# A change to a kernel

A Trainium2 kernel in raw Bass. Each change is traced through the code before it is run; then its result is given, and at the end why.

## The inputs

From the reference program:

~~~python
kernel_name = 'mk_adj_preln_d1_adj_256_38f256'
_drawn_inputs = setup_inputs
def setup_inputs(seed: int = 0):
    np.random.seed(seed)
    _w = jnp.asarray
    def _rec_inputs():
        import jax
        import jax.numpy as jnp
        _gk = jax.random.key(seed)
        x = -0.0005207 + 1.001 * jax.random.normal(jax.random.fold_in(_gk, 1), (8192, 256), jnp.float32)
        _w = (1.0 + jnp.arange(8192, dtype=jnp.float32)) ** -0.5
        _w = _w / _w.mean()
        _pij = jnp.clip(0.000488281 * _w[:, None] * _w[None, :], 0.0, 1.0)
        _a = jax.random.uniform(jax.random.fold_in(_gk, 2), (8192, 8192)) < _pij
        _a = jnp.logical_or(_a, jnp.eye(8192, dtype=bool))
        _af = _a.astype(jnp.float32)
        adj = _af
        return x, adj
    x, adj = _rec_inputs()
    def _L0_gnn_setup():
        import jax, jax.numpy as jnp
        import numpy as np
        N = 8192
        F = 256
        NEG_INF = -9000000000000000.0
        ALPHA = 0.2
        THRESH = 1e-06
        key = jax.random.key(seed)
        k1, k2, k3, k4 = jax.random.split(key, 4)
        x = jax.random.normal(k1, (N, F), jnp.float32)
        h0 = jax.random.normal(k2, (N, F), jnp.float32)
        limit = float(np.sqrt(6.0 / (2 * F + 1)) * 1.414)
        a = jax.random.uniform(k3, (2 * F, 1), jnp.float32, -limit, limit)
        temp = jnp.zeros((5,), jnp.float32)
        adj = jax.random.bernoulli(k4, 0.005, (N, N)).astype(jnp.float32)
        adj = jnp.maximum(adj, jnp.eye(N, dtype=jnp.float32))
        return {'x': x, 'h0': h0, 'a': a, 'temp': temp, 'adj': adj, 'l': 1}
    _L0_gnn_all = _L0_gnn_setup()
    _L0_gnn_in = {k: v for k, v in _L0_gnn_all.items() if k in ('h0', 'a', 'temp', )}
    del _L0_gnn_all
    return {
        "x": x,
        "adj": adj,
        "L0_gnn_h0": _L0_gnn_in["h0"],
        "L0_gnn_a": _L0_gnn_in["a"],
        "L0_gnn_temp": _L0_gnn_in["temp"],
    }
def setup_inputs(seed=0):
    import zlib
    import numpy as np
    out = dict(_drawn_inputs(seed))
    spreads = {'L0_gnn_temp': (0.0, 0.8)}
    factors = {}
    for name, (base, spread) in spreads.items():
        noise = np.random.default_rng([zlib.crc32(name.encode()), seed]).standard_normal(out[name].shape)
        drawn = base * np.exp(spread * noise) if base else spread * noise
        out[name] = jnp.asarray(drawn.astype(out[name].dtype))
    for name, factor in factors.items():
        out[name] = (out[name] * factor).astype(out[name].dtype)
    return out
~~~

## The kernel

This version passes the check below. Parts that the changes do not touch are left out, as marked.

~~~python
import concourse.bass as bass
from concourse import mybir
from contextlib import ExitStack
fp32 = mybir.dt.float32
i32 = mybir.dt.int32
bf16 = mybir.dt.bfloat16
ALU = mybir.AluOpType
ACT = mybir.ActivationFunctionType
AX = mybir.AxisListType
def adj_preln_kernel(nc, x, adj, h0, a, temp, out):
    N, F = x.shape
    P = 128
    NT = N // P
    AUG = F + 8
    COL_F2, COL_F1 = F, F + 1
    GT = 8
    HALF = N // 2
    NG = NT // GT
# ... lines 19 to 22 left out
    KR = 16
# ... lines 24 to 26 left out
    RING = 4
    FW = 512
    NB = N // FW
# ... lines 30 to 33 left out
    NEG = 9.0e15
    ALPHA = 0.2
    THRESH = 1e-6
    EPS = 1e-5
    ctx = ExitStack()
    with ctx:
        def sb(name, shape, dt=fp32):
            return ctx.enter_context(nc.sbuf_tensor(name, shape, dt))
        def pb(name, shape, dt=fp32):
            return ctx.enter_context(nc.psum_tensor(name, shape, dt))
        def sem(name):
            return ctx.enter_context(nc.semaphore(name))
        haug_d = nc.dram_tensor("haug_d", (N, AUG), fp32).ap()
        feat_d = nc.dram_tensor("feat_d", (N, F), fp32).ap()
        f2_d = nc.dram_tensor("f2_d", (NT, P), fp32).ap()
        pt_d = nc.dram_tensor("pt_d", (NT, P, N), fp32).ap()
        ident = sb("ident", [P, P])
        zeros = sb("zeros", [P, P])
        a_row = sb("a_row", [P, 2 * F])
        temp_b = sb("temp_b", [P, 5])
        coe = sb("coe", [P, 5])
        one_m = sb("one_m", [P, 5])
        one_c0 = sb("one_c0", [P, 2])
        F1 = sb("F1", [P, NT])
        F2 = sb("F2", [P, NT])
        INVZ = sb("INVZ", [P, NT])
        ROWS = sb("ROWS", [P, NT])
# ... lines 61 to 65 left out
        SW = sb("SW", [P, NT])
        SELF = sb("SELF", [P, NT])
        SELF2 = sb("SELF2", [P, NT])
        SSELF = sb("SSELF", [P, NT])
        DROP = sb("DROP", [P, NT])
        SDG = sb("SDG", [P, 2, P], bf16)
        PLACE = sb("PLACE", [P, 2 * FW - P], bf16)
        OFFS = sb("OFFS", [1, NT], i32)
        ZQ = sb("ZQ", [P, NT, 2])
        CTL = sb("CTL", [1, NT, 2], i32)
        ARR = sb("ARR", [1, NT], i32)
        kcc = sb("kcc", [1, 2])
        FLG = sb("FLG", [1, NT])
        LIST = sb("LIST", [1, NT], i32)
        COUNT = sb("COUNT", [1, 1], i32)
        R = sb("R", [P, 6 * CW + 2 * CB * AUG + AUG])
        W2 = sb("W2", [P, 2, N])
        X = R[:, 0:2 * GT * F].rearrange("p (u b f) -> p u b f", u=2, b=GT)
        HO = 2 * GT * F
        H = R[:, HO:HO + 2 * GT * AUG].rearrange("p (u b f) -> p u b f", u=2, b=GT)
        SC = R[:, 0:2 * CW].rearrange("p (u c) -> p u c", u=2)
        PC = R[:, 2 * CW:4 * CW].rearrange("p (u c) -> p u c", u=2)
        PT = R[:, 4 * CW:6 * CW].rearrange("p (u c) -> p u c", u=2)
        HB = R[:, 6 * CW:6 * CW + 2 * CB * AUG].rearrange("p (u b f) -> p u b f", u=2, b=CB)
        FB = R[:, 6 * CW:6 * CW + 2 * CB * F].rearrange("p (u b f) -> p u b f", u=2, b=CB)
# ... lines 91 to 102 left out
        SG = sb("SG", [P, 2, N], bf16)
        FOLD = sb("FOLD", [P, NB, P], bf16)
# ... lines 105 to 110 left out
        ABOVE = sb("ABOVE", [P, 1])
        DEG = sb("DEG", [P, 2, 2])
# ... lines 113 to 125 left out
        DG = sb("DG", [P, 2, KR, P])
# ... lines 127 to 149 left out
        XHO = sb("XHO", [P, 3, 2, F])
        XTS, H0S, OTS = (XHO[:, i] for i in range(3))
        KB = XHO[:, 0:2].rearrange("p a b f -> p a (b f)")
        COLS = XHO[:, 2].rearrange("p a f -> p (a f)")[:, 0:FW // 2].bitcast(bf16)
# ... lines 154 to 161 left out
        back = sb("back", [1, NT])
        ONE_R = sb("ONE_R", [1, NT])
# ... lines 164 to 171 stand in the diff
        Qc = sb("Qc", [P, 2 * CP])
        T0 = sb("T0", [P, F])
        XT, H0T, OT, FT, T2 = XTS[:, 0], H0S[:, 0], OTS[:, 0], FTS[:, 0], FTS[:, 1]
        TP = [pb(f"TP{u}", [P, CW]) for u in range(2)]
        ACCS = [pb(f"ACC{u}", [P, 2 * F])[:, 0:F] for u in range(2)]
        ACC = ACCS[0]
        MISC = pb("MISC", [P, 4 * P])
        MOV = pb("MOV", [P, 4 * P])
        SUMS, SPR = TP[0][:, FW:FW + 2 * KC], TP[1][:, FW:FW + K + 2]
        SPW = MISC[:, 0:K]
        KP = [TP[u][:, 0:FW] for u in range(2)]
        class Steps:
            def __init__(self, eng, s, base, per):
                self.eng, self.s, self.base, self.per, self.k = eng, s, base, per, 0
            def mark(self, ins):
                self.k += 1
                ins.then_inc(self.s, 1)
            def need(self):
                self.eng.wait_ge(self.s, self.base + self.k)
            def __call__(self, ins):
                self.mark(ins)
                self.need()
            def end(self):
                assert self.k == self.per, self.k
        consts_loaded = sem("consts_loaded")
        ident_made = sem("ident_made")
        exp_made = sem("exp_made")
        x_loaded = [sem(f"x_loaded{u}") for u in range(2)]
        x_free = [sem(f"x_free{u}") for u in range(2)]
        var_ready = sem("var_ready")
        sqrt_made = sem("sqrt_made")
        norm_ready = sem("norm_ready")
        h_made = sem("h_made")
        h_done = [sem(f"h_done{u}") for u in range(2)]
        h_stored = [sem(f"h_stored{u}") for u in range(2)]
        h_free = [sem(f"h_free{u}") for u in range(2)]
# ... lines 208 to 220 stand in the diff
            @block.sync
            def _(sp):
# ... lines 223 to 238 stand in the diff
                nc.gpsimd.memset(H[:, :, :, F + 2:AUG], 0.0).then_inc(pads_set, 1)
                nc.gpsimd.memset(R[:, HO + 2 * GT * AUG:], 0.0)
                nc.gpsimd.memset(ONES_K[:], 1.0)
                nc.gpsimd.memset(ABOVE[:], -2.0 ** -27)
                nc.gpsimd.iota(KB[:, 0], pattern=[[1, FW]], base=-FW // 2, channel_multiplier=0, allow_small_or_imprecise_dtypes=True)
# ... lines 244 to 256 left out
                nc.gpsimd.iota(OFFS[:].rearrange("one (g s) -> one g s", s=FW // P), pattern=[[0, NT * P // FW], [-P, FW // P]], base=FW - P, channel_multiplier=0).then_inc(tri_set, 1)
                pool.wait_ge(tri_set, 1)
# ... lines 259 to 262 left out
                nc.gpsimd.memset(ident[:], 0.0).then_inc(ident_made, 1)
                pool.wait_ge(ident_made, 1)
                nc.gpsimd.affine_select(out=ident[:], in_=ident[:], compare_op=ALU.not_equal, fill=1.0, base=0,
                                        pattern=[[-1, P]], channel_multiplier=1).then_inc(ident_made, 1)
                for u in range(2):
                    pool.sem_inc(h_free[u], 1)
                with pool.Fori(0, NG // 2) as q:
                    for u in range(2):
                        pool.wait_ge(h_done[u], q + 1)
                        pool.dma_start(haug_g[bass.ds(2 * q + u, 1)].rearrange("g p b f -> (g p) b f"), H[:, u]).then_inc(h_stored[u], 16)
                    for u in range(2):
                        pool.wait_ge(h_stored[u], 16 * q + 16)
                        pool.sem_inc(h_free[u], 1)
            @block.scalar
            def _(act):
                act.wait_ge(consts_loaded, 32)
# ... lines 279 to 361 stand in the diff
            step(nc.vector.tensor_scalar(t, hrow, coef, None, ALU.mult))
# ... lines 363 to 374 stand in the diff
        ctl_ready = sem("ctl_ready")
        edges_ready = sem("edges_ready")
# ... lines 377 to 395 left out
        def turns(eng, body, head, stop, last, between=None):
# ... lines 397 to 400 left out
            with eng.Fori(head // 2, stop // 2) as q:
                for u in range(2):
                    body(2 * q + u, q, u, lambda l: True)
            for t in range(stop, last):
# ... lines 405 to 413 stand in the diff
            return eng.value_load(CTL[0:1, bass.ds(t, 1), 1:2].rearrange("a b c -> a (b c)"), min_val=16, max_val=16 * KS1 * NT)
        def gather_slots(pool, t, g, ids, table, w, arrived):
            slots = slots_of(pool, t)
            def one(k):
                with pool.If(slots > k + 1):
# ... lines 419 to 434 stand in the diff
                                    in_offset=bass.IndirectOffsetOnAxis(ap=idt, axis=0),
                                    bounds_check=N - 1, oob_is_err=False).then_inc(arrived, 16)
        def each_slot(eng, t, do):
            slots = slots_of(eng, t)
# ... lines 439 to 454 stand in the diff
            act.drain().then_inc(done, 1)
        def products(pe, t, u, g, rw, done):
# ... lines 457 to 464 stand in the diff
                def body(t, q, u, live):
                    if live(2):
                        ts, qs, us = earlier(t, q, u, 2)
                        at_least(sp, feat_made, ts - 1)
                        sp.dma_start(HTS[:, us], haug_d[bass.ds(ts * P, P), :]).then_inc(own_h_loaded[us], 16)
                    if live(4):
                        ts, qs, us = earlier(t, q, u, 4)
                        sp.wait_ge(feat_made, ts + 1)
                        sp.dma_start(feat_d[bass.ds(ts * P, P), :], FTS[:, us]).then_inc(feat_kept[us], 16)
                    if live(-4):
# ... lines 475 to 495 stand in the diff
                                         accum_out=msm[:, u, 2:3]).then_inc(w_made, 1)
                    act.wait_ge(w_made, t + 1)
                    nc.scalar.activation(WQ[:], WS[:, u], ACT.Square, accum_out=msm[:, u, 3:4])
                    nc.scalar.copy(SW[:, bass.ds(t, 1)], WS[:, u, K:K + 1]).then_inc(sums_ready, 1)
                    diagonals(act, t, u, WS[:, u], diag_ready)
                    nc.scalar.copy(WGT[:, bass.ds(t, 1)].rearrange("p a k -> p (a k)"), WS[:, u, 0:KR])
                    nc.scalar.copy(IDX[:, bass.ds(t, 1)].rearrange("p a k -> p (a k)"), IDS[:, u])
                    nc.scalar.copy(JT[:, bass.ds(t, 1)], IDT[:, u:u + 1])
                    act.wait_ge(sums_ready, t + 1)
                    nc.scalar.copy(ZQ[:, bass.ds(t, 1)].rearrange("p a k -> p (a k)"), msm[:, u, 2:4]).then_inc(lists_kept, 1)
# ... lines 506 to 519 stand in the diff
                        weights(2 * q + u, q, u)
            @block.gpsimd
            def _(pool):
# ... lines 523 to 527 left out
                    pool.sem_inc(tail_begun, 1)
                    gather_tail(pool, G[:, u], IDT[:, u:u + 1], haug_d, AUG, gathered[u])
# ... lines 530 to 547 stand in the diff
                        pe.wait_ge(parts_ready, tb + 1)
# ... lines 549 to 555 stand in the diff
                        pe.wait_ge(diag_ready, tb + 1)
                        pe.wait_ge(rw_ready, tb + 1)
                        products(pe, tb, ub, G[:, ub], RW[:, ub], prod_ready)
                    if live(0):
                        pe.wait_ge(counts_ready, t + 1)
# ... lines 561 to 574 stand in the diff
                IOTAK = IOTAE[:, 0:K]
                ts, tt, stt = nc.vector.tensor_scalar, nc.vector.tensor_tensor, nc.vector.scalar_tensor_tensor
                mx, swap = nc.vector.max, nc.vector.match_replace
                def body(t, q, u, live):
# ... lines 579 to 581 left out
                    kk = K if isinstance(t, int) and t < HEAD else KL
# ... lines 583 to 586 left out
                    col = bass.ds(t, 1)
                    cb, cc = bass.ds(tb, 1), bass.ds(tc, 1)
                    deg, want, empty, n, neq, base, n_all, D, pre, left, end = (cnt[:, i:i + 1] for i in range(11))
# ... lines 590 to 592 left out
                    if on:
                        dve.wait_ge(folded, t + 1)
                        tt(deg, DEG[:, u, 0:1], DEG[:, u, 1:2], ALU.add).then_inc(deg_taken, 1)
                    if on_b:
                        dve.wait_ge(gathered[ub], arrival_of(dve, tb))
                        ts(M24[:], IOTAK, kb, G[:, ub, KR, COL_F2:COL_F2 + 1], ALU.is_equal, ALU.mult)
                        tt(U[:], G[:, ub, 0:KR, COL_F2], MASKD[:, ub], ALU.mult).then_inc(parts_ready, 1)
                    if on:
# ... lines 601 to 604 left out
                        swap(KB[:, 0], FOUND[:, 0:8], KP[u], EMPTY).then_inc(keys_taken[u], 1)
                        dve.wait_ge(keys_taken[u], q + 1)
# ... lines 607 to 707 left out
                    if on_c:
                        C_.need()
                        tt(FTS[:, uc], T0[:], FTS[:, uc], ALU.subtract).then_inc(feat_made, 1)
                    if on:
# ... lines 712 to 724 left out
                        ts(RC[:], NEGD[:], n_all, 0.0, ALU.add, ALU.max).then_inc(counts_ready, 1)
# ... lines 726 to 741 left out
                        stt(RE[:, u], IOTAE[:], end, AGE[:], ALU.is_lt, ALU.mult).then_inc(edges_ready, 1)
# ... lines 743 to 748 left out
                        A_.mark(ts(ROWE[:, col], SPR[:, K:K + 1], 0.0, None, ALU.add))
                        A_.need()
                        A_(stt(JNKV[:], IOTAK, ke, SPR[:, 0:K], ALU.is_equal, ALU.mult, accum_out=VE[:]))
                        ts(IDT[:, u:u + 1], VE[:], OUT, None, ALU.add).then_inc(tail_ready, 1)
                        ts(RT[:, u], IOTA1[:], ROWE[:, col], None, ALU.is_equal)
                        A_.end()
                    if on_b:
                        B_.end()
                    if on_c:
# ... lines 758 to 766 stand in the diff
                for r in range(1, NT // RING):
                    step(tt(lkey[:, 1, RING * r:RING * r + RING], lkey[:, 1, RING * r:RING * r + RING],
                            lkey[:, 1, RING * (r - 1):RING * r], ALU.add))
                nc.vector.tensor_copy(ARR[:], lkey[:, 1])
                step(stt(lkey[:, 0], FLG[:], 0.0, ONE_R[:], ALU.is_gt, ALU.mult, accum_out=ksm[:, 3:4]))
                nc.vector.tensor_copy(COUNT[:], ksm[:, 3:4])
                step(tt(lkey[:, 1], lkey[:, 0], back[:], ALU.mult))
# ... lines 774 to 814 left out
        with nc.Block() as block:
# ... lines 816 to 830 left out
            def _(act):
                act.wait_ge(f2b_loaded, 16)
                act.sem_inc(a_free, 1)
                def body(n):
                    d = tile_of(act, n)
                    with act.Fori(0, CP) as c2:
                        for u in range(2):
                            act.wait_ge(sc_free[u], n * CP + c2 + 1)
                            act.wait_ge(f2b_loaded, 16)
                            nc.scalar.activation(SC[:, u], F2B[:, bass.ds((2 * c2 + u) * CW, CW)], ACT.Identity,
                                                 bias=F1[:, bass.ds(d, 1)]).then_inc(sc_ready[u], 1)
                    act.wait_ge(max_ready, n + 1)
                    with act.Fori(0, CP) as c2:
                        for u in range(2):
                            act.wait_ge(tp_done[u], n * CP + c2 + 1)
                            act.wait_ge(f2b_loaded, 16)
                            nc.scalar.activation(PC[:, u], A[:, bass.ds((2 * c2 + u) * CW, CW)], ACT.Exp,
                                                 bias=dsm[:, 1:2], accum_out=Zc[:, bass.ds(2 * c2 + u, 1)]).then_inc(pc_ready[u], 1)
                            act.wait_ge(pc_ready[u], n * CP + c2 + 1)
                            nc.scalar.activation(SC[:, u], PC[:, u], ACT.Square,
                                                 accum_out=Qc[:, bass.ds(2 * c2 + u, 1)]).then_inc(sq_done[u], 1)
# ... lines 852 to 918 left out
            def _(pe):
# ... lines 920 to 922 left out
                def body(n):
                    pe.wait_ge(acc_free, n + 1)
                    nc.tensor.matmul(ACC, zeros[:], a_row[:, 0:F], start=True, stop=False)
                    with pe.Fori(0, CP) as c2:
                        for u in range(2):
                            cc = n * CP + c2
                            pe.wait_ge(pc_ready[u], cc + 1)
                            for b in range(CB):
                                ins = nc.tensor.transpose(TP[u][:, b * P:(b + 1) * P], PC[:, u, b * P:(b + 1) * P], ident[:])
# ... lines 932 to 934 left out
                            for b in range(CB):
                                ins = nc.tensor.matmul(ACC, PT[:, u, b * P:(b + 1) * P], HB[:, u, b, 0:F], start=False, stop=False)
# ... lines 937 to 939 left out
        def out_steps(step, acc, xr, fr, h0r, invz, rows, s, t, o, products=None):
# ... lines 941 to 950 left out
        coefs_made = sem("coefs_made")
# ... lines 952 to 958 left out
        S0A, S1A = SELF, SELF2
# ... lines 960 to 969 left out
        with nc.Block() as block:
            @block.sync
            def _(sp):
                def body(t, r, v, live):
                    if live(0):
                        sp.wait_ge(out_made, t - 3 + RING)
# ... lines 976 to 978 left out
                    if live(3):
                        ts_, rs, vs = ring_earlier(t, r, v, 3)
                        sp.wait_ge(out_made, ts_ + 1 + RING)
                        sp.dma_start(out[bass.ds(ts_ * P, P), :], OR[:, vs]).then_inc(out_kept[vs], 16)
                ring_turns(sp, body, 1, 3)
                for v in range(RING):
                    sp.wait_ge(out_kept[v], 16 * (NT // RING))
            @block.scalar
            def _(act):
                def body(t, r, v, live):
                    act.wait_ge(staged, t + 1)
                    act.wait_ge(prod2_ready, t - 1 + RING)
# ... lines 991 to 1000 left out
            def _(pe):
                def body(t, r, v, live):
                    pe.wait_ge(diag2_ready, t + 1)
                    pe.wait_ge(out_made, t - 1 + RING)
                    pe.wait_ge(gathered2[v], pe.value_load(ARR[0:1, bass.ds(t, 1)], min_val=16, max_val=16 * KS1 * NT))
                    products(pe, t, v % 2, RINGS[v], RWR[:, v], prod2_ready)
                pe.sem_inc(prod2_ready, RING)
# ... lines 1008 to 1020 stand in the diff
                    nc.vector.tensor_copy(IDR[:, v], IDX[:, bass.ds(t, 1)].rearrange("p a k -> p (a k)"))
                    nc.vector.tensor_copy(IDT[:, v:v + 1], JT[:, bass.ds(t, 1)])
                    nc.vector.tensor_copy(WSR[:, v], WGT[:, bass.ds(t, 1)].rearrange("p a k -> p (a k)")).then_inc(staged, 1)
                def finish(t, r, v):
                    step = Steps(dve, s4_step, t * 2, 2)
                    dve.wait_ge(t2_loaded[v], 48 * r + 48)
                    step(nc.vector.scalar_tensor_tensor(TR[:, v % 2], FR[:, v], S0A[:, bass.ds(t, 1)], XR[:, v], ALU.mult, ALU.add))
                    step.mark(nc.vector.scalar_tensor_tensor(TR[:, v % 2], H0R[:, v], one_c0[:, 1:2], TR[:, v % 2], ALU.mult, ALU.add))
                    at_least(dve, out_kept[v], 16 * r)
                    dve.wait_ge(prod2_ready, t + 1 + RING)
                    step.need()
                    nc.vector.scalar_tensor_tensor(OR[:, v], ACCS[v % 2], S1A[:, bass.ds(t, 1)], TR[:, v % 2], ALU.mult, ALU.add).then_inc(out_made, 1)
                    step.end()
# ... lines 1034 to 1039 stand in the diff
                ring_turns(dve, body, 1, 3)
        p2_loaded = [sem(f"p2_loaded{u}") for u in range(2)]
        p2_used = [sem(f"p2_used{u}") for u in range(2)]
# ... lines 1043 to 1049 left out
        with nc.Block() as block:
# ... lines 1051 to 1065 left out
            def _(pe):
                for u in range(2):
                    pe.sem_inc(p2_used[u], 1)
                def body(n):
                    pe.wait_ge(acc2_free, n + 1)
                    nc.tensor.matmul(ACC, zeros[:], a_row[:, 0:F], start=True, stop=False)
                    with pe.Fori(0, CP) as c2:
                        for u in range(2):
                            cc = n * CP + c2
                            pe.wait_ge(p2_loaded[u], 32 * cc + 32)
                            for b in range(CB):
                                ins = nc.tensor.matmul(ACC, PT[:, u, b * P:(b + 1) * P], FB[:, u, b], start=False, stop=False)
                            ins.then_inc(p2_used[u], 1)
                    nc.tensor.matmul(ACC, zeros[:], a_row[:, 0:F], start=False, stop=True).then_inc(acc2_ready, 1)
# ... lines 1080 to 1125 left out
~~~

## The check

Each version is built for the chip and then run in the instruction-level simulator with its race detector on. The run must end, and the outputs must be finite and agree with the reference within bounds. A version can fail by a data race, a semaphore race, a deadlock, NaN or inf, wrong values, a read of memory that it has not written, or a refusal by the build. The simulator fills memory that was never written with NaN and refuses most reads of bytes that still belong to an earlier tile.

## Change 1, to the kernel above

~~~diff
--- before.py
+++ after.py
@@ -164,8 +164,8 @@
         lkey = sb("lkey", [1, 3, NT])
         st = sb("st", [P, GT, 6])
         mv = sb("mv", [P, 5, GT])
-        sm = sb("sm", [P, 6, GT])
-        jnk = SG[:].rearrange("p u w -> p (u w)")[:, 0:2 * GT * F].rearrange("p (b f) -> p b f", f=F)
+        sm = sb("sm", [P, 2, 6, GT])
+        jnk = DG[:].rearrange("p u k e -> p (u k e)").rearrange("p (b f) -> p b f", f=F)
         f2t = sb("f2t", [NT, P])
         dsm = sb("dsm", [P, 16])
         Zc = sb("Zc", [P, 2 * CP])
@@ -208,13 +208,43 @@
         pads_set = sem("pads_set")
         prep_step = sem("prep_step")
         self_step = sem("self_step")
-        f2_all = sem("f2_all")
         f2_turned = sem("f2_turned")
         f2_copied = sem("f2_copied")
         f2_stored = sem("f2_stored")
         adj_loaded = [[sem(f"adj_loaded{u}{h}") for h in range(2)] for u in range(2)]
         diag_loaded = sem("diag_loaded")
         tri_set = sem("tri_set")
+        fold_set = sem("fold_set")
+        drop_set = sem("drop_set")
+        sg_ready = [[sem(f"sg_ready{u}{h}") for h in range(2)] for u in range(2)]
+        folded = sem("folded")
+        self_ready = sem("self_ready")
+        keys_taken = [sem(f"keys_taken{u}") for u in range(2)]
+        def half(h):
+            return slice(h * HALF, (h + 1) * HALF)
+        def at_least(eng, s, v):
+            if not (isinstance(v, int) and v <= 0):
+                eng.wait_ge(s, v)
+        def load_adj(sp, t, u, h):
+            sp.dma_start(W2[:, u, half(h)], adj[t * P:(t + 1) * P, half(h)]).then_inc(adj_loaded[u][h], 16)
+        def signs(act, t, q, u, h):
+            act.wait_ge(adj_loaded[u][h], 16 * q + 16)
+            nc.scalar.activation(SG[:, u, half(h)], W2[:, u, half(h)], ACT.Sign, scale=2.0 ** 100,
+                                 bias=ABOVE[:], accum_out=DEG[:, u, h:h + 1]).then_inc(sg_ready[u][h], 1)
+            if h == 0:
+                nc.scalar.mul(SDG[:, u], ident[:], DROP[:, bass.ds(t, 1)]).then_inc(self_ready, 1)
+        def fold(pe, t, q, u, b0, b1):
+            if b0 == 0:
+                at_least(pe, keys_taken[u], q)
+                nc.tensor.matmul(KP[u], FOLD[:, 0], COLS[:], start=True, stop=False)
+            for b in range(b0, b1):
+                if b % (NB // 2) == 0:
+                    pe.wait_ge(sg_ready[u][b // (NB // 2)], q + 1)
+                nc.tensor.matmul(KP[u], FOLD[:, b], SG[:, u, b * FW:(b + 1) * FW], start=False, stop=False)
+            if b1 == NB:
+                off = pe.value_load(OFFS[0:1, bass.ds(t, 1)], min_val=0, max_val=FW - P)
+                pe.wait_ge(self_ready, t + 1)
+                nc.tensor.matmul(KP[u], SDG[:, u], PLACE[:, bass.ds(off, FW)], start=False, stop=True).then_inc(folded, 1)
         x_g = x.rearrange("(g b p) f -> g p b f", b=GT, p=P)
         haug_g = haug_d.rearrange("(g b p) f -> g p b f", b=GT, p=P)
         with nc.Block() as block:
@@ -223,16 +253,16 @@
                 sp.dma_start(SELF[:], adj.rearrange("a b -> (a b)")[0:N * N:N + 1].rearrange("(t p) -> p t", p=P), allow_slow_non_contiguous=True).then_inc(diag_loaded, 16)
                 sp.dma_start(a_row[:], a.rearrange("f one -> one f").broadcast_to([P, 2 * F])).then_inc(consts_loaded, 16)
                 sp.dma_start(temp_b[:], temp.rearrange("(one k) -> one k", one=1).broadcast_to([P, 5])).then_inc(consts_loaded, 16)
-                with sp.Fori(0, NG // 2) as q:
-                    for u in range(2):
-                        sp.wait_ge(x_free[u], q + 1)
-                        sp.dma_start(X[:, u], x_g[bass.ds(2 * q + u, 1)].rearrange("g p b f -> (g p) b f")).then_inc(x_loaded[u], 16)
+                for g in range(NG):
+                    sp.wait_ge(x_free[g % 2], g // 2 + 1)
+                    sp.dma_start(X[:, g % 2], x_g[g]).then_inc(x_loaded[g % 2], 16)
+                    if g in (3, 4, 5):
+                        load_adj(sp, (g - 3) // 2, (g - 3) // 2, (g - 3) % 2)
+                load_adj(sp, 1, 1, 1)
                 for u in range(2):
                     for h in range(2):
-                        sp.dma_start(W2[:, u, h * HALF:(h + 1) * HALF], adj[u * P:(u + 1) * P, h * HALF:(h + 1) * HALF]).then_inc(adj_loaded[u][h], 16)
-                sp.wait_ge(f2_copied, 1)
-                sp.dma_start(f2_d, f2t[:]).then_inc(f2_stored, 16)
-                sp.wait_ge(f2_stored, 16)
+                        sp.wait_ge(sg_ready[u][h], 1)
+                        load_adj(sp, 2 + u, u, h)
             @block.gpsimd
             def _(pool):
                 nc.gpsimd.memset(zeros[:], 0.0)
@@ -279,83 +309,102 @@
                 nc.scalar.activation(coe[:], temp_b[:], ACT.Exp, scale=-1.0).then_inc(exp_made, 1)
                 for u in range(2):
                     act.sem_inc(x_free[u], 1)
-                with act.Fori(0, NG // 2) as q:
-                    for u in range(2):
-                        act.wait_ge(var_ready, 2 * q + u + 1)
-                        nc.scalar.activation(sm[:, 1], sm[:, 0], ACT.Sqrt).then_inc(sqrt_made, 1)
-                        act.wait_ge(norm_ready, 2 * q + u + 1)
-                        act.wait_ge(h_free[u], q + 1)
-                        for b in range(GT):
-                            ins = nc.scalar.activation(H[:, u, b, 0:F], X[:, u, b], ACT.Relu,
-                                                       bias=sm[:, 5, b:b + 1], scale=sm[:, 4, b:b + 1])
-                        ins.then_inc(h_made, 1)
-                        act.drain().then_inc(x_free[u], 1)
-                act.wait_ge(f2_turned, 1)
-                nc.scalar.copy(f2t[:], MISC[0:NT, 0:P]).then_inc(f2_copied, 1)
+                for g in range(NG):
+                    u = g % 2
+                    act.wait_ge(var_ready, g + 1)
+                    nc.scalar.activation(sm[:, u, 1], sm[:, u, 0], ACT.Sqrt).then_inc(sqrt_made, 1)
+                    act.wait_ge(norm_ready, g + 1)
+                    act.wait_ge(h_free[u], g // 2 + 1)
+                    for b in range(GT):
+                        ins = nc.scalar.activation(H[:, u, b, 0:F], X[:, u, b], ACT.Relu,
+                                                   bias=sm[:, u, 5, b:b + 1], scale=sm[:, u, 4, b:b + 1])
+                    ins.then_inc(h_made, 1)
+                    act.drain().then_inc(x_free[u], 1)
+                    if g == 4:
+                        act.wait_ge(tri_set, 1)
+                        act.wait_ge(drop_set, 1)
+                    if g >= 4:
+                        signs(act, (g - 4) // 2, 0, (g - 4) // 2, g % 2)
             @block.tensor
             def _(pe):
                 pe.wait_ge(ident_made, 2)
-                pe.wait_ge(f2_all, 1)
-                nc.tensor.transpose(MISC[0:NT, 0:P], F2[:], ident[:]).then_inc(f2_turned, 1)
+                pe.wait_ge(tri_set, 1)
+                pe.wait_ge(fold_set, 1)
+                fold(pe, 0, 0, 0, 0, NB)
+                fold(pe, 1, 0, 1, 0, NB // 2)
             @block.vector
             def _(dve):
-                PER = 9
+                step = Steps(dve, prep_step, 0, 4 + 9 * NG)
+                def stats(g):
+                    u = g % 2
+                    dve.wait_ge(x_loaded[u], 16 * (g // 2) + 16)
+                    for b in range(GT):
+                        ins = nc.vector.bn_stats(st[:, b, :], X[:, u, b])
+                    step(ins)
+                    nc.vector.tensor_tensor(mv[:, 0], st[:, :, 1], st[:, :, 4], ALU.add)
+                    nc.vector.tensor_tensor(mv[:, 1], st[:, :, 1], st[:, :, 4], ALU.subtract)
+                    step(nc.vector.tensor_tensor(mv[:, 2], st[:, :, 2], st[:, :, 5], ALU.add))
+                    nc.vector.tensor_tensor(mv[:, 3], mv[:, 1], mv[:, 1], ALU.mult)
+                    step(nc.vector.tensor_scalar(mv[:, 4], mv[:, 2], 1.0 / F, EPS, ALU.mult, ALU.add))
+                    nc.vector.scalar_tensor_tensor(sm[:, u, 0], mv[:, 3], 0.25, mv[:, 4], ALU.mult,
+                                                   ALU.add).then_inc(var_ready, 1)
+                def norm(g):
+                    u = g % 2
+                    dve.wait_ge(sqrt_made, g + 1)
+                    step(nc.vector.reciprocal(sm[:, u, 2], sm[:, u, 1]))
+                    step(nc.vector.tensor_tensor(sm[:, u, 3], sm[:, u, 2], sm[:, u, 0], ALU.mult))
+                    step(nc.vector.tensor_tensor(sm[:, u, 2], sm[:, u, 3], sm[:, u, 1], ALU.add))
+                    step(nc.vector.reciprocal(sm[:, u, 3], sm[:, u, 2]))
+                    step(nc.vector.tensor_scalar_mul(sm[:, u, 4], sm[:, u, 3], 2.0))
+                    nc.vector.scalar_tensor_tensor(sm[:, u, 5], mv[:, 0], -0.5, sm[:, u, 4], ALU.mult,
+                                                   ALU.mult).then_inc(norm_ready, 1)
+                def dots(g, b0, b1):
+                    u = g % 2
+                    if b0 == 0:
+                        dve.wait_ge(h_made, g + 1)
+                    for b in range(b0, b1):
+                        for k, (col, w) in enumerate(((COL_F1, a_row[:, 0:F]), (COL_F2, a_row[:, F:2 * F]))):
+                            ins = nc.vector.scalar_tensor_tensor(jnk[:, 2 * b + k], H[:, u, b, 0:F], 1.0, w, ALU.mult, ALU.mult,
+                                                                 accum_out=H[:, u, b, col:col + 1])
+                    if b1 == GT:
+                        step(ins)
+                        nc.vector.tensor_copy(F1[:, g * GT:(g + 1) * GT], H[:, u, :, COL_F1])
+                        nc.vector.tensor_copy(F2[:, g * GT:(g + 1) * GT], H[:, u, :, COL_F2]).then_inc(h_done[u], 1)
+                dve.wait_ge(pads_set, 1)
+                stats(0)
+                dve.wait_ge(ident_made, 2)
+                for b in range(NB):
+                    nc.vector.tensor_scalar_mul(FOLD[:, b], ident[:], float(2 ** (b + 8)))
+                nc.vector.tensor_scalar_mul(COLS[:], KB[:, 0], 2.0 ** -8)
+                nc.vector.tensor_scalar_mul(PLACE[:, FW - P:FW], ident[:], 2.0 ** 8).then_inc(fold_set, 1)
+                norm(0)
                 dve.wait_ge(exp_made, 1)
-                step = Steps(dve, prep_step, 0, 4)
                 step(nc.vector.tensor_scalar_add(one_m[:], coe[:], 1.0))
                 step(nc.vector.reciprocal(coe[:], one_m[:]))
                 step(nc.vector.tensor_scalar(one_m[:], coe[:], -1.0, 1.0, ALU.mult, ALU.add))
                 nc.vector.tensor_tensor(one_c0[:, 0:1], one_m[:, 1:2], coe[:, 0:1], ALU.mult)
                 step(nc.vector.tensor_tensor(one_c0[:, 1:2], one_m[:, 1:2], one_m[:, 0:1], ALU.mult))
+                for g in range(NG):
+                    if g + 1 < NG:
+                        stats(g + 1)
+                    dots(g, 0, GT // 2)
+                    if g + 1 < NG:
+                        norm(g + 1)
+                    dots(g, GT // 2, GT)
+                    if g == 0:
+                        own = Steps(dve, self_step, 0, 2)
+                        dve.wait_ge(diag_loaded, 16)
+                        own(nc.vector.tensor_scalar(SELF[:], SELF[:], 0.0, None, ALU.is_gt))
+                        own(nc.vector.tensor_scalar(SELF2[:], SELF[:], 2 * NEG, -NEG, ALU.mult, ALU.add))
+                        nc.vector.tensor_tensor(DROP[:], DROP[:], SELF[:], ALU.mult).then_inc(drop_set, 1)
+                        own.end()
                 step.end()
-                dve.wait_ge(ident_made, 2)
-                for b in range(NB):
-                    nc.vector.tensor_scalar_mul(FOLD[:, b], ident[:], float(2 ** (b + 8)))
-                nc.vector.tensor_scalar_mul(COLS[:], KB[:, 0], 2.0 ** -8)
-                dve.wait_ge(pads_set, 1)
-                nc.vector.tensor_scalar_mul(PLACE[:, FW - P:FW], ident[:], 2.0 ** 8)
-                with dve.Fori(0, NG // 2) as q:
-                    for u in range(2):
-                        step = Steps(dve, prep_step, 4 + (2 * q + u) * PER, PER)
-                        dve.wait_ge(x_loaded[u], 16 * q + 16)
-                        for b in range(GT):
-                            ins = nc.vector.bn_stats(st[:, b, :], X[:, u, b])
-                        step(ins)
-                        nc.vector.tensor_tensor(mv[:, 0], st[:, :, 1], st[:, :, 4], ALU.add)
-                        nc.vector.tensor_tensor(mv[:, 1], st[:, :, 1], st[:, :, 4], ALU.subtract)
-                        step(nc.vector.tensor_tensor(mv[:, 2], st[:, :, 2], st[:, :, 5], ALU.add))
-                        nc.vector.tensor_tensor(mv[:, 3], mv[:, 1], mv[:, 1], ALU.mult)
-                        step(nc.vector.tensor_scalar(mv[:, 4], mv[:, 2], 1.0 / F, EPS, ALU.mult, ALU.add))
-                        nc.vector.scalar_tensor_tensor(sm[:, 0], mv[:, 3], 0.25, mv[:, 4], ALU.mult,
-                                                       ALU.add).then_inc(var_ready, 1)
-                        dve.wait_ge(sqrt_made, 2 * q + u + 1)
-                        step(nc.vector.reciprocal(sm[:, 2], sm[:, 1]))
-                        step(nc.vector.tensor_tensor(sm[:, 3], sm[:, 2], sm[:, 0], ALU.mult))
-                        step(nc.vector.tensor_tensor(sm[:, 2], sm[:, 3], sm[:, 1], ALU.add))
-                        step(nc.vector.reciprocal(sm[:, 3], sm[:, 2]))
-                        step(nc.vector.tensor_scalar_mul(sm[:, 4], sm[:, 3], 2.0))
-                        nc.vector.scalar_tensor_tensor(sm[:, 5], mv[:, 0], -0.5, sm[:, 4], ALU.mult,
-                                                       ALU.mult).then_inc(norm_ready, 1)
-                        dve.wait_ge(h_made, 2 * q + u + 1)
-                        for b in range(GT):
-                            for k, (col, w) in enumerate(((COL_F1, a_row[:, 0:F]), (COL_F2, a_row[:, F:2 * F]))):
-                                ins = nc.vector.scalar_tensor_tensor(jnk[:, 2 * b + k], H[:, u, b, 0:F], 1.0, w, ALU.mult, ALU.mult,
-                                                                     accum_out=H[:, u, b, col:col + 1])
-                        step(ins)
-                        g8 = (2 * q + u) * GT
-                        nc.vector.tensor_copy(F1[:, bass.ds(g8, GT)], H[:, u, :, COL_F1])
-                        nc.vector.tensor_copy(F2[:, bass.ds(g8, GT)], H[:, u, :, COL_F2]).then_inc(h_done[u], 1)
-                        step.end()
-                dve.drain().then_inc(f2_all, 1)
-                dve.wait_ge(diag_loaded, 16)
-                step = Steps(dve, self_step, 0, 6)
-                step.mark(nc.vector.tensor_scalar(SELF[:], SELF[:], 0.0, None, ALU.is_gt))
+                dve.wait_ge(h_done[1], NG // 2)
+                step = Steps(dve, self_step, 2, 3)
                 step(nc.vector.tensor_tensor(SSELF[:], F1[:], F2[:], ALU.add))
                 step(nc.vector.scalar_tensor_tensor(SSELF[:], SSELF[:], ALPHA, SSELF[:], ALU.mult, ALU.max))
-                step(nc.vector.tensor_scalar(SELF2[:], SELF[:], 2 * NEG, -NEG, ALU.mult, ALU.add))
                 step(nc.vector.tensor_tensor(SSELF[:], SSELF[:], SELF2[:], ALU.min))
-                nc.vector.tensor_tensor(DROP[:], DROP[:], SELF[:], ALU.mult)
-                step(nc.vector.tensor_scalar(SELF2[:], SELF[:], 2.0, float(-N), ALU.mult, ALU.add))
+                nc.vector.tensor_scalar(SELF2[:], SELF[:], 2.0, float(-N), ALU.mult, ALU.add)
                 step.end()
         def feat_steps(step, acc, hrow, invz, rows, coef, t, ft):
             step(nc.vector.tensor_tensor(coef, one_m[:, 2:3], rows, ALU.subtract))
@@ -363,12 +412,8 @@
             step(nc.vector.scalar_tensor_tensor(t, acc, invz, t, ALU.mult, ALU.add))
             step(nc.vector.tensor_scalar(ft, t, -THRESH, THRESH, ALU.max, ALU.min))
             return nc.vector.tensor_tensor(ft, t, ft, ALU.subtract)
-        sg_ready = [[sem(f"sg_ready{u}{h}") for h in range(2)] for u in range(2)]
-        folded = sem("folded")
         deg_taken = sem("deg_taken")
         lists_kept = sem("lists_kept")
-        self_ready = sem("self_ready")
-        keys_taken = [sem(f"keys_taken{u}") for u in range(2)]
         own_h_loaded = [sem(f"own_h_loaded{u}") for u in range(2)]
         counts_ready = sem("counts_ready")
         sums_made = sem("sums_made")
@@ -405,9 +450,6 @@
                 body(t, t // 2, t % 2, lambda l: 0 <= t - l < NT)
         def earlier(t, q, u, l):
             return t - l, q - (l + 1 - u) // 2, (u + l) % 2
-        def at_least(eng, s, v):
-            if not (isinstance(v, int) and v <= 0):
-                eng.wait_ge(s, v)
         def slots_of(eng, t):
             return eng.value_load(CTL[0:1, bass.ds(t, 1), 0:1].rearrange("a b c -> a (b c)"), min_val=1, max_val=KS1)
         def arrival_of(eng, t):
@@ -419,16 +461,12 @@
                     pool.indirect_dma_start(out=g[:, k, 0:w], out_offset=None, in_=table,
                                             in_offset=bass.IndirectOffsetOnAxis(ap=ids[:, k:k + 1], axis=0),
                                             bounds_check=N - 1, oob_is_err=False).then_inc(arrived, 16)
-                with pool.Else():
-                    pool.nop()
             def some(k):
                 for i in range(k, k + KG):
                     one(i)
                 if k + KG < KR:
                     with pool.If(slots > k + KG + 1):
                         some(k + KG)
-                    with pool.Else():
-                        pool.nop()
             some(0)
         def gather_tail(pool, g, idt, table, w, arrived):
             pool.indirect_dma_start(out=g[:, KR, 0:w], out_offset=None, in_=table,
@@ -439,16 +477,12 @@
             def one(k):
                 with eng.If(slots > k + 1):
                     do(k)
-                with eng.Else():
-                    eng.nop()
             def some(k):
                 for i in range(k, k + KG):
                     one(i)
                 if k + KG < KR:
                     with eng.If(slots > k + KG + 1):
                         some(k + KG)
-                    with eng.Else():
-                        eng.nop()
             some(0)
         def diagonals(act, t, u, weights, done):
             each_slot(act, t, lambda k: nc.scalar.mul(DG[:, u, k], ident[:], weights[:, k:k + 1]))
@@ -457,8 +491,6 @@
             nc.tensor.matmul(ACCS[u], ZB[:], COLS[:, 0:F], start=True, stop=False)
             each_slot(pe, t, lambda k: nc.tensor.matmul(ACCS[u], DG[:, u, k], g[:, k, 0:F], start=False, stop=False))
             nc.tensor.matmul(ACCS[u], rw, g[:, KR, 0:F], start=False, stop=True).then_inc(done, 1)
-        def half(h):
-            return slice(h * HALF, (h + 1) * HALF)
         with nc.Block() as block:
             @block.sync
             def _(sp):
@@ -475,21 +507,14 @@
                         for h in range(2):
                             sp.wait_ge(sg_ready[u][h], q + 2)
                             sp.dma_start(W2[:, u, half(h)], adj[bass.ds(t * P + 4 * P, P), half(h)]).then_inc(adj_loaded[u][h], 16)
-                for u in range(2):
-                    for h in range(2):
-                        sp.wait_ge(sg_ready[u][h], 1)
-                        sp.dma_start(W2[:, u, half(h)], adj[(2 + u) * P:(3 + u) * P, half(h)]).then_inc(adj_loaded[u][h], 16)
+                sp.wait_ge(f2_copied, 1)
+                sp.dma_start(f2_d, f2t[:]).then_inc(f2_stored, 16)
                 turns(sp, body, 4, NT - 4, NT + 4)
+                sp.wait_ge(f2_stored, 16)
                 for u in range(2):
                     sp.wait_ge(feat_kept[u], 16 * (NT // 2))
             @block.scalar
             def _(act):
-                def signs(t, q, u, h):
-                    act.wait_ge(adj_loaded[u][h], 16 * q + 16)
-                    nc.scalar.activation(SG[:, u, half(h)], W2[:, u, half(h)], ACT.Sign, scale=2.0 ** 100,
-                                         bias=ABOVE[:], accum_out=DEG[:, u, h:h + 1]).then_inc(sg_ready[u][h], 1)
-                    if h == 0:
-                        nc.scalar.mul(SDG[:, u], ident[:], DROP[:, bass.ds(t, 1)]).then_inc(self_ready, 1)
                 def weights(t, q, u):
                     act.wait_ge(top_ready, t + 1)
                     nc.scalar.activation(WS[:, u], SCR[:, u], ACT.Exp, bias=msm[:, u, 1:2],
@@ -506,14 +531,13 @@
                 def body(t, q, u, live):
                     if live(-2):
                         act.wait_ge(deg_taken, t + 1)
-                        signs(t + 2, q + 1, u, 0)
+                        signs(act, t + 2, q + 1, u, 0)
                     if live(2):
                         weights(*earlier(t, q, u, 2))
                     if live(-2):
-                        signs(t + 2, q + 1, u, 1)
-                for u in range(2):
-                    for h in range(2):
-                        signs(u, 0, u, h)
+                        signs(act, t + 2, q + 1, u, 1)
+                act.wait_ge(f2_turned, 1)
+                nc.scalar.copy(f2t[:], MISC[0:NT, 0:P]).then_inc(f2_copied, 1)
                 turns(act, body, 2, NT - 2, NT - 2)
                 with act.Fori(NT // 2 - 2, NT // 2) as q:
                     for u in range(2):
@@ -530,18 +554,6 @@
                 turns(pool, body, 0, NT, NT)
             @block.tensor
             def _(pe):
-                def fold(t, q, u, b0, b1):
-                    if b0 == 0:
-                        at_least(pe, keys_taken[u], q)
-                        nc.tensor.matmul(KP[u], FOLD[:, 0], COLS[:], start=True, stop=False)
-                    for b in range(b0, b1):
-                        if b % (NB // 2) == 0:
-                            pe.wait_ge(sg_ready[u][b // (NB // 2)], q + 1)
-                        nc.tensor.matmul(KP[u], FOLD[:, b], SG[:, u, b * FW:(b + 1) * FW], start=False, stop=False)
-                    if b1 == NB:
-                        off = pe.value_load(OFFS[0:1, bass.ds(t, 1)], min_val=0, max_val=FW - P)
-                        pe.wait_ge(self_ready, t + 1)
-                        nc.tensor.matmul(KP[u], SDG[:, u], PLACE[:, bass.ds(off, FW)], start=False, stop=True).then_inc(folded, 1)
                 def body(t, q, u, live):
                     tb, qb, ub = earlier(t, q, u, 2)
                     if live(2):
@@ -549,7 +561,7 @@
                         nc.tensor.matmul(MOV[:, 0:K], RT[:, ub], M24[:], start=True, stop=False)
                         nc.tensor.matmul(MOV[:, 0:KR], ident[:], U[:], start=False, stop=True).then_inc(moved, 1)
                     if live(-1):
-                        fold(t + 1, q + u, 1 - u, NB // 2, NB)
+                        fold(pe, t + 1, q + u, 1 - u, NB // 2, NB)
                     if live(2):
                         pe.wait_ge(w_made, tb + 1)
                         nc.tensor.matmul(SPW, RE[:, ub], WS[:, ub, 0:K], start=True, stop=True).then_inc(w_spread, 1)
@@ -561,14 +573,13 @@
                         nc.tensor.matmul(SUMS[:, 0:KC], ONESB[:], RC[:], start=True, stop=True)
                         nc.tensor.matmul(SUMS[:, KC:2 * KC], TRI[:], RC[:], start=True, stop=True).then_inc(sums_made, 1)
                         if live(-2):
-                            fold(t + 2, q + 1, u, 0, NB // 4)
+                            fold(pe, t + 2, q + 1, u, 0, NB // 4)
                         pe.wait_ge(edges_ready, t + 1)
                         nc.tensor.matmul(SPR, RE[:, u], ED[:], start=True, stop=True).then_inc(spread, 1)
                         if live(-2):
-                            fold(t + 2, q + 1, u, NB // 4, NB // 2)
+                            fold(pe, t + 2, q + 1, u, NB // 4, NB // 2)
                 pe.sem_inc(prod_ready, 2)
-                fold(0, 0, 0, 0, NB)
-                fold(1, 0, 1, 0, NB // 2)
+                nc.tensor.transpose(MISC[0:NT, 0:P], F2[:], ident[:]).then_inc(f2_turned, 1)
                 turns(pe, body, 2, NT - 2, NT + 2)
             @block.vector
             def _(dve):
@@ -758,9 +769,12 @@
                         C_.end()
                 turns(dve, body, HEAD, NT, NT + 3, lambda: nc.vector.memset(TOPR[:, KL:K], 0.0))
                 list_step = sem("list_step")
-                step = Steps(dve, list_step, 0, 4 + 2 * (NT // 8) + NT // RING)
+                step = Steps(dve, list_step, 0, 7 + 2 * (NT // 8) + NT // RING)
                 dve.wait_ge(lists_kept, NT)
                 nc.vector.reciprocal(INVZ[:], ZQ[:, :, 0])
+                step(ts(lkey[:, 0], FLG[:], -1.0, 1.0, ALU.mult, ALU.add))
+                step(tt(lkey[:, 0], CTL[:, :, 0], lkey[:, 0], ALU.mult))
+                step(ts(CTL[:, :, 0], lkey[:, 0], 1.0, None, ALU.max))
                 step(ts(lkey[:, 1], CTL[:, :, 0], 16.0, None, ALU.mult))
                 step(tt(ROWS[:], ZQ[:, :, 1], INVZ[:], ALU.mult))
                 nc.vector.scalar_tensor_tensor(ROWS[:], ROWS[:], 0.5, INVZ[:], ALU.mult, ALU.mult)
@@ -1008,13 +1022,14 @@
                 ring_turns(pe, body, 0, 0)
             @block.vector
             def _(dve):
-                step = Steps(dve, coefs_made, 0, 5)
-                step(nc.vector.tensor_scalar(S0A[:], ROWS[:], coe[:, 1:2], one_c0[:, 0:1], ALU.mult, ALU.add))
-                step(nc.vector.tensor_scalar(S1A[:], S0A[:], coe[:, 3:4], -1.0, ALU.mult, ALU.mult))
-                step(nc.vector.scalar_tensor_tensor(S1A[:], S1A[:], coe[:, 1:2], INVZ[:], ALU.add, ALU.mult))
-                step(nc.vector.tensor_tensor(SW[:], S1A[:], SW[:], ALU.mult))
-                step(nc.vector.tensor_tensor(S0A[:], S0A[:], SW[:], ALU.add))
-                step.end()
+                def coefs():
+                    step = Steps(dve, coefs_made, 0, 5)
+                    step(nc.vector.tensor_scalar(S0A[:], ROWS[:], coe[:, 1:2], one_c0[:, 0:1], ALU.mult, ALU.add))
+                    step(nc.vector.tensor_scalar(S1A[:], S0A[:], coe[:, 3:4], -1.0, ALU.mult, ALU.mult))
+                    step(nc.vector.scalar_tensor_tensor(S1A[:], S1A[:], coe[:, 1:2], INVZ[:], ALU.add, ALU.mult))
+                    step(nc.vector.tensor_tensor(SW[:], S1A[:], SW[:], ALU.mult))
+                    step(nc.vector.tensor_tensor(S0A[:], S0A[:], SW[:], ALU.add))
+                    step.end()
                 def stage(t, v):
                     dve.wait_ge(prod2_ready, t - 3 + RING)
                     nc.vector.tensor_scalar(RWR[:, v], IOTA1[:], ROWE[:, bass.ds(t, 1)], WE[:, bass.ds(t, 1)], ALU.is_equal, ALU.mult)
@@ -1034,6 +1049,8 @@
                 def body(t, r, v, live):
                     if live(0):
                         stage(t, v)
+                    if isinstance(t, int) and t == 1:
+                        coefs()
                     if live(3):
                         finish(*ring_earlier(t, r, v, 3))
                 dve.sem_inc(out_made, RING)
~~~

### Trace

1. The hunks, in order.
 - `sm` becomes `[P, 2, 6, GT]`, and `jnk` moves from `SG` to `DG`.
 - `f2_all` goes. `fold_set` and `drop_set` are new. `signs`, `fold`, `half`, `at_least` and their semaphores move up, and `load_adj` is new.
 - Block 1 sync: x loads are unrolled with adj loads between them, and tiles 2 and 3 are loaded there too.
 - Block 1 scalar: unrolled, with `signs` from g=4. Tensor: `fold` of tile 0 and half of tile 1. Vector: pipelined `stats`/`norm`/`dots`, with the SELF/DROP work moved after group 0.
 - `Else: nop` is dropped in the slot trees.
 - Block 2: the f2 transpose, copy and store move there, and the initial folds and signs leave it.
 - List tail: three steps rewrite `CTL[:, :, 0]`.
 - Block 4: `coefs` runs at t == 1.

2. Sizes. `DG` is 2*16*128 = 4096 fp32, and `jnk` needs 16*256 = 4096. `sm` grows by 6*8*4 = 192 bytes per partition. `SG` is now written by `signs` during block 1, so `jnk` had to leave it. The printed users of `DG` are `diagonals` and `products`, in later blocks. Lines 244-256 are left out, so whether Pool writes `DG` there cannot be read.

3. Step counts. `stats` has 3 steps, `norm` 5, `dots` 1 (only when b1 == GT), so 9 per group. NG = 64/8 = 8. The constants add 4, giving 4 + 72, which is `4 + 9 * NG`. `own` has 2 against 2. The later `Steps(dve, self_step, 2, 3)` has 3, with waits at 3, 4, 5. All three `end()` asserts hold.

4. Does `stats(g+1)` destroy what `norm(g)` still reads in the single `mv`? The order is stats(0), norm(0), stats(1), dots(0, first), norm(1), dots(0, second), stats(2). The last read of `mv[:, 0]` in norm(0) precedes stats(1), which does `step(ins)` on bn_stats before writing `mv[:, 0]`. The Vector queue is strict FIFO, and a counted completion of the later bn_stats covers the earlier read. `st` is rewritten only after steps that cover its readers.

5. `sm` parity. ACT's Relu of group g reads `sm[:, u, 4]` and `5`. Those bytes are next written in norm(g+2), issued after dots(g+1, first), which waited `h_made` >= g+2. `sm[:, u, 1]` is rewritten by Sqrt(g+2) after `var_ready` g+3, behind norm(g) on Vector. Closed.

6. Can the group pipeline lock up? norm(g+1) waits `sqrt_made` g+2, and ACT reaches that Sqrt after Relu(g). Relu(g) needs `h_free[u]` >= g//2+1, the store of g-2, whose `h_done` came from dots(g-2, second), already issued. For g=6, sync needs `x_free[0]` >= 4: one initial, then groups 0, 2, 4. For g=7 it needs `x_free[1]` >= 4, given by group 5, which follows signs(0, h0); that adj half was queued at sync's g=3. The halves signed at ACT's g=5, 6, 7 are queued at sync's g=4, g=5 and after the loop. No cycle.

7. Constants. ACT's `signs` needs `ABOVE` (`tri_set` >= 1, a later Pool instruction), `ident` and `DROP`. `drop_set` comes from Vector after its `ident_made` >= 2 wait, so both are covered. Vector writes FOLD, COLS and PLACE after that same wait, and the last write signals `fold_set`, which PE awaits. `OFFS` is the `tri_set` instruction itself, and PE awaits it. The in-place product on `DROP` relies on its Pool initialisation being in omitted lines before `ident_made`, as the old placement did too.

8. adj buffers. `load_adj(sp, 2 + u, u, h)` follows `sg_ready[u][h]` >= 1, so `W2` has been read. The `adj_loaded` wait for 16 was already met before that second DMA starts, so its 16 belong only to the wait for 32 at q=1. Block 2's loop waits `q + 2` for tile 4 onward, which agrees with counts of 1 and 2.

9. `fold` across blocks. KP[1] holds tile 1's first half when block 1 ends; block 2 at t=0 issues `fold(pe, t + 1, q + u, 1 - u, NB // 2, NB)` with start False. Between them PE transposes into `MISC`, a separate tensor from `TP`. The Trainium skill's PSUM page says clearing acts on a bank and its written quadrants. A transpose into another bank leaves KP[1]'s written bits alone. `KP` is `[:, 0:FW]` of TP, 512 fp32, one bank, and SUMS/SPR start at FW in the next bank.

10. `MISC` reuse in block 2. ACT copies `MISC[0:NT, 0:P]`, then later runs `weights`, whose activation signals `w_made`. PE writes `SPW = MISC[:, 0:K]` only after `w_made` >= tb + 1. ACT FIFO puts the copy before it, so there is no bank conflict. Sync waits `f2_copied` before storing `f2t` and waits `f2_stored` at the block's end; `f2_stored` no longer closes block 1, but the load signalling `f2b_loaded` is awaited in the later block.

11. End of block 1. The last `SELF2` write has no increment. Are its later readers ordered? Their lines are omitted. Blocks already hand over data such as `F1` to ACT's bias with no wait of its own in the reading block, so the block boundary likely orders Vector's last `SELF2` write before its later readers too; how it drains is not printed. `F1` and `F2` themselves are completed by `dve.wait_ge(h_done[1], NG // 2)`: groups 1, 3, 5, 7 give 4, and group 6's copies are earlier on the queue.

12. Slot trees. `If` without `Else` skips the body when false. Waits use `arrival_of` or ARR, and increments inside are unchanged in number.

13. CTL rewrite. Three added steps turn 4 into 7. With FLG = 0 the factor is 1 and slots stay. With FLG >= 1 the product is <= 0 and max gives 1, so only the tail remains. The next step multiplies the new CTL by 16, so ARR agrees with gathers in block 4: slots=1 means 16 from `gather_tail`. `diagonals` and `products` take the same value, and `min_val=1` holds. Tiles are listed by `FLG > 0` for the dense recomputation, so their sparse result need only be finite: zero matmul plus the gathered tail row.

14. Can the CTL write race with block 2 readers? ACT's last slot load precedes its final `lists_kept`, and Vector waits NT. Pool's last load precedes the gathers awaited through `gathered[ub]`. PE's last load precedes the product signalling `prod_ready`; stage C consumes that product, though its wait line is omitted. FLG's writer is omitted too; a Vector write in the turns before `C_.need()` would be complete.

15. `coefs` at t == 1. `ring_turns(dve, body, 1, 3)` must decide `live(3)` statically for t=0..2, so round 0 passes integers and t == 1 occurs once. finish(0) comes at t=3, after its five stepped writes. `stage` reads no S0A, S1A or SW. `dve.wait_ge(prod2_ready, t - 3 + RING)` at t=1 wants 2, and PE gives RING at once.

16. Weighing: every printed count, order and size closes. The riskiest new access is the early write of `SG`, `SDG` and KP in block 1, closed by `drop_set`, `fold_set`, `tri_set` and the move of `jnk`. Next is the CTL overwrite, closed by `lists_kept` and the earlier product waits. What remains rests on omitted lines about `DG`, `FLG` and `SELF2`. The forecast is a pass.

Verdict before the run: it passes the check (chance of passing: 83 in 100).

### Result

The version passed the check. It also gave the right result on a Trainium2 chip.

## Why change 1 passed

A near version failed with a data race:

~~~text
RaceCondition: Single-core race (core 0)
READ(F1) without proper synchronization with prior op WRITE(F1) which is DVE instruction #329, but this READ is only synchronized with DVE instructions through #328.
Prior Instruction I-770 : DVE TensorCopy wait:S[prep_step]>=76 out=[dt.float32@F1_set+56:[[64, 128], [1, 8]]] in=[dt.float32@R_set+6465:[[10632, 128], [264, 8]]] 
Current Instruction I-772 : DVE TensorTensor out=[dt.float32@SSELF_set:[[64, 128], [1, 64]]] in=[dt.float32@F1_set:[[64, 128], [1, 64]], dt.float32@F2_set:[[64, 128], [1, 64]]] op=AluOpType.add  update:S[self_step]++1
~~~

From that version to this one:

~~~diff
--- before.py
+++ after.py
@@ -400,4 +400,5 @@
                         own.end()
                 step.end()
+                dve.wait_ge(h_done[1], NG // 2)
                 step = Steps(dve, self_step, 2, 3)
                 step(nc.vector.tensor_tensor(SSELF[:], F1[:], F2[:], ALU.add))
~~~

The change removes `dve.drain().then_inc(f2_all, 1)`, which stood between the last copies into `F1` and `F2` and the sum that reads them. In the new order `dots(7, GT // 2, GT)` issues `step(ins)`, then the two `tensor_copy` instructions, and the SSELF sum follows. The last `prep_step` wait is for 4 + 9 * 8 = 76, the value in the message. It covers the dot products but neither copy. `step.end()` is only a Python assert and orders nothing.

The near version lacks `dve.wait_ge(h_done[1], NG // 2)`. Its race is exactly there: the write is to `F1_set+56`, the eight columns of group 7, and the reader is the `SSELF` add over all 64 columns, synchronized through #328 while the write is #329.

In the passing version `h_done[1]` is raised by the `F2` copies of groups 1, 3, 5 and 7, so 4 means that the last `F2` copy has completed, and the `F1` copy is ahead of it on the same in-order queue.

The rule is in the message and in the Trainium skill's VectorE page: queue order alone does not make a same-engine read after a write safe. What the near version would do on a chip was not run.

The trace in hindsight. The forecast was right. Step 11 decided it: it counts `h_done[1]` to 4 from groups 1, 3, 5, 7 and places group 6's copies earlier on the queue. Step 16 then names the early `SG`, `SDG` and KP writes as the riskiest, though the near version broke at the `F1` read. Step 6 leaves out a wait. Pool's loop raises `h_free[0]` only after it has also waited for `h_done[1]` of the same `q`, so for even g from 2 on Relu(g) also needs dots(g-1, second). That call is issued before norm(g+1), so there is still no cycle. Steps 2, 7, 11, 14 and 15 rested partly on left-out lines: Pool's use of `DG`, the initialisation of `DROP`, the readers of `SELF2`, the writer of `FLG` and stage C's wait, and the body of `ring_turns`. The simulator found no race or wrong value in any of them for this run, which settles those doubts for the checker; the chip run shows a right result once.

To carry over. When a change removes a Vector drain between writes and a later Vector read of the same bytes, find the last write, and check that a completion wait placed before the read counts that write or a later one on the queue, not merely the step before it.
